# A change to a kernel

A Trainium2 kernel in raw Bass. Each change is traced through the code before it is run; then its result is given, and at the end why.

## The inputs

From the reference program:

~~~python
kernel_name = 'mk_cond_resid_d1_seqx_r2_4bcdfd'
_drawn_inputs = setup_inputs
def setup_inputs(seed: int=0):
    np.random.seed(seed)
    _w = jnp.asarray
    def _rec_inputs():
        import jax
        import jax.numpy as jnp
        _rk = jax.random.key(seed)
        x = 4.136e-05 + 0.9999 * jax.random.normal(jax.random.fold_in(_rk, 1), (32, 512, 512), jnp.float32)
        _lenS = 512 - jax.random.randint(jax.random.fold_in(_rk, 7), (32,), 0, max(1, 512 // 4) + 1, jnp.int32)
        _lenS2 = 512 - jax.random.randint(jax.random.fold_in(_rk, 8), (32,), 0, max(1, 512 // 4) + 1, jnp.int32)
        cond_1024 = -0.00608245 + 1.00131 * jax.random.normal(jax.random.fold_in(_rk, 11), (32, 512), jnp.float32)
        return (x, cond_1024)
    x, cond_1024 = _rec_inputs()
    def _L0_cond_setup():
        import jax, jax.numpy as jnp
        import numpy as np
        B, T, D_IN, V_IN, E = (64, 128, 512, 512, 512)
        key = jax.random.key(seed)
        ks = jax.random.split(key, 16)
        s = 0.01
        return {'video': jax.random.normal(ks[0], (B, V_IN), jnp.float32), 'seq': jax.random.normal(ks[1], (B, T, D_IN), jnp.float32), 'W_z': jax.random.normal(ks[2], (D_IN, E), jnp.float32) * s, 'U_z': jax.random.normal(ks[3], (E, E), jnp.float32) * s, 'C_z': jax.random.normal(ks[4], (V_IN, E), jnp.float32) * s, 'b_z': jnp.zeros((E,), jnp.float32), 'W_r': jax.random.normal(ks[5], (D_IN, E), jnp.float32) * s, 'U_r': jax.random.normal(ks[6], (E, E), jnp.float32) * s, 'C_r': jax.random.normal(ks[7], (V_IN, E), jnp.float32) * s, 'b_r': jnp.zeros((E,), jnp.float32), 'W': jax.random.normal(ks[8], (D_IN, E), jnp.float32) * s, 'U': jax.random.normal(ks[9], (E, E), jnp.float32) * s, 'C': jax.random.normal(ks[10], (V_IN, E), jnp.float32) * s, 'b': jnp.zeros((E,), jnp.float32)}
    _L0_cond_all = _L0_cond_setup()
    _L0_cond_in = {k: v for k, v in _L0_cond_all.items() if k in ('W_z', 'U_z', 'C_z', 'b_z', 'W_r', 'U_r', 'C_r', 'b_r', 'W', 'U', 'C', 'b')}
    del _L0_cond_all
    return {'x': x, 'cond_1024': cond_1024, 'L0_cond_W_z': _L0_cond_in['W_z'], 'L0_cond_U_z': _L0_cond_in['U_z'], 'L0_cond_C_z': _L0_cond_in['C_z'], 'L0_cond_b_z': _L0_cond_in['b_z'], 'L0_cond_W_r': _L0_cond_in['W_r'], 'L0_cond_U_r': _L0_cond_in['U_r'], 'L0_cond_C_r': _L0_cond_in['C_r'], 'L0_cond_b_r': _L0_cond_in['b_r'], 'L0_cond_W': _L0_cond_in['W'], 'L0_cond_U': _L0_cond_in['U'], 'L0_cond_C': _L0_cond_in['C'], 'L0_cond_b': _L0_cond_in['b']}
def setup_inputs(seed=0):
    import zlib
    import numpy as np
    out = dict(_drawn_inputs(seed))
    spreads = {'L0_cond_b_z': (0.0, 0.8), 'L0_cond_b_r': (0.0, 0.8), 'L0_cond_b': (0.0, 0.1)}
    factors = {'L0_cond_W_z': 3.823,
     'L0_cond_U_z': 8.0,
     'L0_cond_C_z': 4.656,
     'L0_cond_W_r': 8.0,
     'L0_cond_U_r': 8.0,
     'L0_cond_C_r': 8.0}
    for name, (base, spread) in spreads.items():
        noise = np.random.default_rng([zlib.crc32(name.encode()), seed]).standard_normal(out[name].shape)
        drawn = base * np.exp(spread * noise) if base else spread * noise
        out[name] = jnp.asarray(drawn.astype(out[name].dtype))
    for name, factor in factors.items():
        out[name] = (out[name] * factor).astype(out[name].dtype)
    return out
~~~

## The kernel

This version passes the check below.

~~~python
import concourse.bass as bass
from concourse import mybir
from contextlib import ExitStack
def conditioned_gru_residual_kernel(nc, x, cond, W_z, U_z, C_z, b_z, W_r, U_r, C_r, b_r, W_h, U_h, C_h, b_h, out):
    f32, f16, bf16, i32 = mybir.dt.float32, mybir.dt.float16, mybir.dt.bfloat16, mybir.dt.int32
    ALU, ACT, AX = mybir.AluOpType, mybir.ActivationFunctionType, mybir.AxisListType
    B, T, D = x.shape
    E = U_z.shape[1]
    P = 128
    J = P // B
    Q = P // B
    N = E // J
    G = 3
    R, Z, C = 0, 1, 2
    BANK = 512
    SET = 4
    BLOCK = 8
    BODY = 8
    BUFS = 4
    OUTS = 2
    STEPS = BLOCK * BODY
    PASSES = T // STEPS
    SLOTS = 4
    HALVES = 2
    PARTS = ((0, 0), (0, 1), (1, 0))
    GROUPS = Q * len(PARTS)
    BEFORE_C = 3
    POW = 14
    LEAST = 2.0 ** -60
    SETS = T // SET
    TOTAL_STEP, POWER_STEP, UP_STEP, DOWN_STEP = 0, 1, 2, 2
    SUM_STEP, WHOLE_STEP, HIGH_STEP, LOW_STEP, TURN_AHEAD = 1, 2, 3, 0, 3
    UZ = G
    SPLITS = (R, Z, C, UZ)
    assert D == E and J * N == E and Q * B == N and T % STEPS == 0
    x_rows = x.rearrange("b (n t) (j e) -> n j b t e", t=BLOCK, j=J)
    out_rows = out.rearrange("b (n t) (j e) -> n j b t e", t=BLOCK, j=J)
    ctx = ExitStack()
    with ctx:
        def sb(name, shape, dt=f32):
            return ctx.enter_context(nc.sbuf_tensor(name, shape, dt))
        def sem(name):
            return ctx.enter_context(nc.semaphore(name))
        u = sb("u", [P, G, Q, E])
        w_stage = sb("w_stage", [P, G, Q, E])
        w = [sb(n, [P, G, Q, E], f16) for n in ("w_hi", "w_lo")]
        uz = [sb(n, [P, Q, E], f16) for n in ("uz_hi", "uz_lo")]
        h_hi, h_lo = sb("h_hi", [P, N], f16), sb("h_lo", [P, N], f16)
        z_up, z_down, z_minus = sb("z_up", [P, 1]), sb("z_down", [P, 1]), sb("z_minus", [P, 1])
        c_w = sb("c_w", [P, G, Q, E])
        x_nat = [sb(f"x_nat{n}", [P, BLOCK, N]) for n in range(BUFS)]
        result = [sb(f"result{n}", [P, BLOCK, N]) for n in range(OUTS)]
        x_abs = sb("x_abs", [P, SET * N], bf16)
        x_sum = sb("x_sum", [P, 3])
        x_pow, x_up, x_down = ([sb(f"{n}{k}", [P, c]) for k in range(2)] for n, c in (("x_pow", 1), ("x_up", 1), ("x_down", G)))
        x_whole = sb("x_whole", [P, SET * N])
        x_parts = [sb(f"x_parts{k}", [P, SET * N, 2], f16) for k in range(2)]
        x_t = sb("x_t", [P, SET, N, 2], f16)
        row_sum, all_sum = sb("row_sum", [P, B]), sb("all_sum", [P, B])
        w_top, w_pow, w_up, w_down = (sb(n, [P, G + 1]) for n in ("w_top", "w_pow", "w_up", "w_down"))
        state = sb("state", [P, SLOTS, N])
        h_t = sb("h_t", [P, N])
        reset = sb("reset", [P, N])
        reset_t = sb("reset_t", [P, N])
        gate_r, gate_z, gate_c = sb("gate_r", [P, N]), sb("gate_z", [P, N]), sb("gate_c", [P, N])
        keep, kept, taken = sb("keep", [P, N]), sb("kept", [P, N]), sb("taken", [P, N])
        cond_nat = sb("cond_nat", [P, N])
        cond_t = sb("cond_t", [P, N])
        bias = sb("bias", [P, G, N])
        base = sb("base", [P, G, N])
        zeros = sb("zeros", [P, BANK], f16)
        banks = [ctx.enter_context(nc.psum_tensor(f"banks{k}", [P, G, BANK], f32)) for k in range(2)]
        p_bank = [ctx.enter_context(nc.psum_tensor(f"p_bank{k}", [P, BANK], f32)) for k in range(2)]
        def cell(k, g):
            return banks[k][:, g, 0:N]
        s_state_zero, s_zeros = sem("s_state_zero"), sem("s_zeros")
        s_cond_in, s_bias_in = sem("s_cond_in"), sem("s_bias_in")
        s_c_in, s_w_in, s_u_in = ([sem(f"{n}{g}") for g in range(G)] for n in ("s_c_in", "s_w_in", "s_u_in"))
        s_cond_t, s_base_mm, s_base, s_bits = sem("s_cond_t"), sem("s_base_mm"), sem("s_base"), sem("s_bits")
        x_in = [sem(f"x_in{n}") for n in range(BUFS)]
        result_out = [sem(f"result_out{n}") for n in range(OUTS)]
        s_row_sum, s_all_sum = sem("s_row_sum"), sem("s_all_sum")
        s_w_top, s_w_total, s_w_link, s_w_up, s_w_hi, s_w_lo = (
            sem(n) for n in ("s_w_top", "s_w_total", "s_w_link", "s_w_up", "s_w_hi", "s_w_lo"))
        h_hi_ready, h_lo_ready, s_z_scale = sem("h_hi_ready"), sem("h_lo_ready"), sem("s_z_scale")
        x_whole_ready, x_down_ready = sem("x_whole_ready"), sem("x_down_ready")
        x_summed, x_totaled, x_link, x_scaled = sem("x_summed"), sem("x_totaled"), sem("x_link"), sem("x_scaled")
        x_hi_ready, x_lo_ready, x_t_ready = sem("x_hi_ready"), sem("x_lo_ready"), sem("x_t_ready")
        seeded, projected = sem("seeded"), sem("projected")
        r_mm, z_mm, c_mm = sem("r_mm"), sem("z_mm"), sem("c_mm")
        r_gate, z_keep, z_gate, c_gate = sem("r_gate"), sem("z_keep"), sem("z_gate"), sem("c_gate")
        reset_ready, reset_t_ready = sem("reset_ready"), sem("reset_t_ready")
        kept_ready, taken_ready = sem("kept_ready"), sem("taken_ready")
        h_ready, h_t_ready, out_ready = sem("h_ready"), sem("h_t_ready"), sem("out_ready")
        def stage_of(g):
            return u[:, Z] if g == UZ else w_stage[:, g]
        def split_of(g, part_):
            return uz[part_][:] if g == UZ else w[part_][:, g]
        def half(a):
            return slice(N // HALVES * a, N // HALVES * (a + 1))
        def part(j):
            return slice(B * j, B * (j + 1))
        def cols(c):
            return slice(N * c, N * (c + 1))
        block = ctx.enter_context(nc.Block())
        @block.sync
        def _(sp):
            def load_x(n, j):
                for p in range(J):
                    sp.dma_start(x_nat[j][part(p)], x_rows[n, p]).then_inc(x_in[j], 16)
            def load_weights(tile, source, done):
                rows = source.rearrange("(j q s) e -> j s q e", j=J, q=Q)
                for p in range(J):
                    sp.dma_start(tile[part(p)], rows[p]).then_inc(done, 16)
            for p in range(J):
                sp.dma_start(cond_nat[part(p)], cond[:, cols(p)]).then_inc(s_cond_in, 16)
            load_x(0, 0)
            for g, m in enumerate((W_r, W_z, W_h)):
                load_weights(w_stage[:, g], m, s_w_in[g])
            load_weights(u[:, Z], U_z, s_u_in[Z])
            for g, b in enumerate((b_r, b_z, b_h)):
                for p in range(J):
                    sp.dma_start(bias[part(p), g], b[cols(p)].unsqueeze(0).to_broadcast([B, N])).then_inc(s_bias_in, 16)
            for g, c in enumerate((C_r, C_z, C_h)):
                load_weights(c_w[:, g], c, s_c_in[g])
            load_x(1, 1)
            load_weights(u[:, R], U_r, s_u_in[R])
            load_weights(u[:, C], U_h, s_u_in[C])
            for n in range(2, BUFS):
                load_x(n, n)
            def block_of_steps(i, j, last):
                n = i * BODY + j
                sp.wait_ge(out_ready, BLOCK * (n + 1) if last else sp.snap(BLOCK * n + BLOCK))
                if not (last and j >= BODY - BUFS):
                    load_x(n + BUFS, j % BUFS)
                for p in range(J):
                    sp.dma_start(out_rows[n, p], result[j % OUTS][part(p)]).then_inc(result_out[j % OUTS], 16)
            with nc.Fori(0, PASSES - 1, engines=[sp.engine], hint_back_edge=True) as i:
                for j in range(BODY):
                    block_of_steps(i, j, False)
            for j in range(BODY):
                block_of_steps(PASSES - 1, j, True)
            for n in range(OUTS):
                sp.wait_ge(result_out[n], 16 * J * (T // BLOCK // OUTS))
        @block.gpsimd
        def _(pool):
            nc.gpsimd.memset(state[:], 0.0).then_inc(s_state_zero, 1)
            nc.gpsimd.memset(h_t[:], 0.0).then_inc(s_state_zero, 1)
            nc.gpsimd.memset(zeros[:], 0.0).then_inc(s_zeros, 1)
            nc.gpsimd.memset(all_sum[:], 1.0).then_inc(s_all_sum, 1)
            nc.gpsimd.memset(row_sum[:], 0.0).then_inc(s_row_sum, 1)
            for p in range(J):
                pool.wait_ge(s_row_sum, p + 1)
                nc.gpsimd.affine_select(out=row_sum[:], in_=row_sum[:], compare_op=ALU.not_equal, fill=1.0, base=-B * p,
                                        pattern=[[-1, B]], channel_multiplier=1).then_inc(s_row_sum, 1)
            pool.wait_ge(s_state_zero, 2)
            pool.sem_inc(h_t_ready, HALVES)
            def rest_of_x(k, sets):
                pool.wait_ge(x_hi_ready, sets)
                nc.gpsimd.tensor_tensor(x_parts[k][:, :, 1], x_whole[:], x_parts[k][:, :, 0], ALU.subtract)\
                    .then_inc(x_lo_ready, 1)
            rest_of_x(0, 1)
            def step(i, tt, first, last):
                s = i * STEPS + tt
                j, t = divmod(tt, BLOCK)
                m = tt // SET + 1
                now = s + 1 if first or last else pool.snap(s + 1)
                pool.wait_ge(z_keep, now)
                nc.gpsimd.tensor_tensor(kept[:], keep[:], state[:, (tt - 1) % SLOTS], ALU.mult).then_inc(kept_ready, 1)
                if tt % SET == LOW_STEP and not (last and m == STEPS // SET):
                    sets = i * (STEPS // SET) + (m + 1)
                    rest_of_x(m % 2, sets if first or last else pool.snap(sets))
                o = j % OUTS
                if t == 0 and (j >= OUTS or not first):
                    pool.wait_ge(result_out[o], 16 * J * (i * (BODY // OUTS) + j // OUTS))
                pool.wait_ge(h_ready, HALVES * (s + 1) if first or last else pool.snap(HALVES * s + HALVES))
                nc.gpsimd.tensor_tensor(result[o][:, t], x_nat[j % BUFS][:, t], state[:, tt % SLOTS], ALU.add)\
                    .then_inc(out_ready, 1)
            for tt in range(STEPS):
                step(0, tt, True, False)
            with nc.Fori(1, PASSES - 1, engines=[pool.engine], hint_back_edge=True) as i:
                for tt in range(STEPS):
                    step(i, tt, False, False)
            for tt in range(STEPS):
                step(PASSES - 1, tt, False, True)
        @block.tensor
        def _(pe):
            def product(out, turned, weights, first=False, halves=None):
                for q in range(Q):
                    if halves is not None and q % (Q // HALVES) == 0:
                        pe.wait_ge(*halves[q * HALVES // Q])
                    for j in range(J):
                        last = nc.tensor.matmul(out[part(j)], turned[:, part(q)], weights[:, q, cols(j)],
                                                start=first and q == 0, stop=q == Q - 1, skip_group_check=True)
                return last
            def project(k, c, g0, g1):
                for f in range(g0, g1):
                    q, (a, b) = f // len(PARTS), PARTS[f % len(PARTS)]
                    for j in range(J):
                        last = nc.tensor.matmul(p_bank[k][part(j), 0:G * N], x_t[:, c, part(q), a],
                                                w[b][:, :, q, cols(j)], start=f == 0, stop=f == GROUPS - 1,
                                                skip_group_check=True)
                    if f == GROUPS - 1:
                        last.then_inc(projected, 1)
            def total(out, ones, of):
                for j in range(J):
                    last = nc.tensor.matmul(out[part(j)], ones[:], of, start=True, stop=True, skip_group_check=True)
                return last
            def total_x(k, c, of, sets):
                pe.wait_ge(x_summed, sets)
                total(p_bank[k][:, G * N + c:G * N + c + 1], row_sum, x_sum[:, of:of + 1]).then_inc(x_totaled, 1)
            def update_product(out, now):
                pe.wait_ge(h_hi_ready, now)
                for a, b in PARTS:
                    if a == 1:
                        pe.wait_ge(h_lo_ready, now)
                    for q in range(Q):
                        for j in range(J):
                            last = nc.tensor.matmul(out[part(j)], (h_hi, h_lo)[a][:, part(q)], uz[b][:, q, cols(j)],
                                                    start=False, stop=q == Q - 1, skip_group_check=True)
                return last
            pe.wait_ge(s_row_sum, J + 1)
            for m in range(2):
                total_x(1, m, 1 + m, m + 1)
            pe.wait_ge(s_all_sum, 1)
            for m, g in enumerate(SPLITS):
                pe.wait_ge(s_w_top, m + 1)
                total(banks[0][:, Z, m:m + 1], all_sum, w_top[:, g:g + 1]).then_inc(s_w_total, 1)
                pe.wait_ge(s_w_up, m + 1)
            pe.wait_ge(s_w_hi, G)
            pe.wait_ge(s_w_lo, G)
            for s in range(2):
                pe.wait_ge(x_t_ready, s + 1)
                project(s, s, 0, GROUPS)
            pe.wait_ge(s_cond_t, 1)
            for g in range(G):
                pe.wait_ge(s_c_in[g], 16 * J)
                product(cell(1, g), cond_t, c_w[:, g], first=True).then_inc(s_base_mm, 1)
            pe.wait_ge(s_zeros, 1)
            pe.wait_ge(s_base, G)
            for k in range(2):
                for g in range(G):
                    nc.tensor.matmul(banks[k][:, g], zeros[:, 0:P], zeros[:], start=True, stop=True).then_inc(s_bits, 1)
            pe.wait_ge(s_w_hi, G + 1)
            pe.wait_ge(s_w_lo, G + 1)
            for g in range(G):
                pe.wait_ge(s_u_in[g], 16 * J)
            def step(m, c, last):
                s = m * SET + c
                k = c % 2
                fill = not (last and s >= T - 2)
                def count(v):
                    return v if last else pe.snap(v)
                now = count(s + 1)
                halves = [count(HALVES * s + (a + 1)) for a in range(HALVES)]
                pe.wait_ge(seeded, now)
                product(cell(k, R), h_t, u[:, R], halves=[(h_t_ready, a) for a in halves]).then_inc(r_mm, 1)
                update_product(cell(k, Z), now).then_inc(z_mm, 1)
                if fill:
                    if c == TOTAL_STEP and not (last and m >= SETS - 2):
                        total_x(TOTAL_STEP % 2, 0, 0, count(m + 3))
                    pe.wait_ge(x_t_ready, count(s + 3))
                    project(k, (c + 2) % SET, 0, BEFORE_C)
                product(cell(k, C), reset_t, u[:, C], halves=[(reset_t_ready, a) for a in halves]).then_inc(c_mm, 1)
                if fill:
                    project(k, (c + 2) % SET, BEFORE_C, GROUPS)
            with pe.Fori(0, SETS - 2) as m:
                for c in range(SET):
                    step(m, c, False)
            for m in range(SETS - 2, SETS):
                for c in range(SET):
                    step(m, c, True)
        @block.scalar
        def _(act):
            def set_of(m):
                return x_nat[m // 2 % BUFS][:, m % 2 * SET:(m % 2 + 1) * SET]
            def sum_x(m, c):
                nc.scalar.activation(x_abs[:], set_of(m), ACT.Abs, accum_out=x_sum[:, c:c + 1]).then_inc(x_summed, 1)
            def whole_x(m):
                nc.scalar.activation(x_whole[:], set_of(m), ACT.Copy, scale=x_up[m % 2][:]).then_inc(x_whole_ready, 1)
            def high_x(m):
                nc.scalar.activation(x_parts[m % 2][:, :, 0], set_of(m), ACT.Copy, scale=x_up[m % 2][:])\
                    .then_inc(x_hi_ready, 1)
            act.wait_ge(x_in[0], 16 * J)
            sum_x(0, 1)
            act.wait_ge(x_summed, 1)
            sum_x(1, 2)
            act.wait_ge(x_scaled, 1)
            whole_x(0)
            high_x(0)
            act.wait_ge(x_scaled, 2)
            act.wait_ge(x_lo_ready, 1)
            whole_x(1)
            high_x(1)
            for m, g in enumerate(SPLITS):
                act.wait_ge(s_w_up, m + 1)
                nc.scalar.activation(split_of(g, 0), stage_of(g), ACT.Copy, scale=w_up[:, g:g + 1]).then_inc(s_w_hi, 1)
            act.wait_ge(x_in[1], 16 * J)
            act.wait_ge(x_summed, 2)
            sum_x(2, 0)
            act.wait_ge(s_z_scale, 1)
            def step(i, tt, last):
                s = i * STEPS + tt
                k = tt % 2
                now = s + 1 if last else act.snap(s + 1)
                act.wait_ge(h_t_ready, HALVES * (s + 1) if last else act.snap(HALVES * s + HALVES))
                nc.scalar.activation(h_hi[:], h_t[:], ACT.Copy, scale=2.0 ** POW).then_inc(h_hi_ready, 1)
                act.wait_ge(r_mm, now)
                nc.scalar.activation(gate_r[:], cell(k, R), ACT.Sigmoid).then_inc(r_gate, 1)
                act.wait_ge(z_mm, now)
                nc.scalar.activation(keep[:], cell(k, Z), ACT.Sigmoid, scale=z_minus[:]).then_inc(z_keep, 1)
                nc.scalar.activation(gate_z[:], cell(k, Z), ACT.Sigmoid, scale=z_down[:]).then_inc(z_gate, 1)
                act.wait_ge(c_mm, now)
                nc.scalar.activation(gate_c[:], cell(k, C), ACT.Tanh).then_inc(c_gate, 1)
                def count(v):
                    return v if last else act.snap(v)
                def more(sets):
                    return not (last and tt // SET + sets >= STEPS // SET)
                m, t = divmod(tt, SET)
                now_m = i * (STEPS // SET) + m
                if t == SUM_STEP and more(3):
                    act.wait_ge(x_totaled, count(now_m + 3))
                    if (m + 3) % 2 == 0:
                        b, u_ = divmod((m + 3) // 2, BUFS)
                        act.wait_ge(x_in[u_], count(16 * J * (i * (BODY // BUFS) + b + 1)))
                    sum_x(m + 3, 0)
                if t == WHOLE_STEP and more(2):
                    act.wait_ge(x_scaled, count(now_m + 3))
                    act.wait_ge(x_lo_ready, count(now_m + 2))
                    whole_x(m + 2)
                if t == HIGH_STEP and more(2):
                    act.wait_ge(x_t_ready, count(SET * (now_m + 1)))
                    high_x(m + 2)
            with nc.Fori(0, PASSES - 1, engines=[act.engine], hint_back_edge=True) as i:
                for tt in range(STEPS):
                    step(i, tt, False)
            for tt in range(STEPS):
                step(PASSES - 1, tt, True)
        @block.vector
        def _(dve):
            V = nc.vector
            links = [0]
            def link(op):
                op.then_inc(s_w_link, 1)
                links[0] += 1
                dve.wait_ge(s_w_link, links[0])
            def up_of(out, power, pow_=POW):
                return V.tensor_scalar(out.bitcast(i32), power.bitcast(i32), -1.0, float((254 + pow_) << 23),
                                       ALU.mult, ALU.add)
            def exponent_of(out, power):
                return V.tensor_scalar(out.bitcast(i32), power.bitcast(i32), 0x7F800000, None, ALU.bitwise_and)
            def power_x(k, total, m, count):
                dve.wait_ge(x_totaled, count(m + 1))
                exponent_of(x_pow[k][:], total).then_inc(x_link, 1)
            def up_x(k, m, count):
                dve.wait_ge(x_link, count(2 * m + 1))
                V.tensor_scalar(x_pow[k][:], x_pow[k][:], LEAST, None, ALU.max).then_inc(x_link, 1)
                dve.wait_ge(x_link, count(2 * m + 2))
                up_of(x_up[k][:], x_pow[k][:]).then_inc(x_scaled, 1)
            def scale_down(k):
                V.tensor_scalar(x_down[k][:], w_down[:, 0:G], x_pow[k][:], None, ALU.mult).then_inc(x_down_ready, 1)
            def turn_x(k, c, sets):
                dve.wait_ge(x_lo_ready, sets)
                V.transpose(x_t[:, c].rearrange("p n a -> p (n a)").bitcast(i32),
                            x_parts[k][:, cols(c)].rearrange("p n a -> p (n a)").bitcast(i32)).then_inc(x_t_ready, 1)
            def seed(k, d, gates):
                for g in gates:
                    last = V.scalar_tensor_tensor(cell(k, g), p_bank[k][:, cols(g)], x_down[d][:, g:g + 1], base[:, g],
                                                  ALU.mult, ALU.add)
                    if g == C:
                        last.then_inc(seeded, 1)
            def top_of_w(m):
                g = SPLITS[m]
                dve.wait_ge((s_u_in[Z] if g == UZ else s_w_in[g]), 16 * J)
                V.tensor_reduce(w_top[:, g:g + 1], stage_of(g), AX.XY, ALU.max, apply_absolute_value=True)\
                    .then_inc(s_w_top, 1)
                dve.wait_ge(s_w_total, m + 1)
                power = w_pow[:, g:g + 1]
                link(V.tensor_copy(power, banks[0][:, Z, m:m + 1]))
                link(exponent_of(power, power))
                link(V.tensor_scalar(power, power, LEAST, None, ALU.max))
                up_of(w_up[:, g:g + 1], power).then_inc(s_w_up, 1)
                link(V.tensor_scalar(w_down[:, g:g + 1], power, 2.0 ** (-2 * POW), None, ALU.mult))
            def rest_of_w(m):
                g = SPLITS[m]
                dve.wait_ge(s_w_hi, m + 1)
                flat = [t.rearrange("p q e -> p (q e)") for t in (split_of(g, 1), stage_of(g), split_of(g, 0))]
                V.scalar_tensor_tensor(flat[0], flat[1], w_up[:, g:g + 1], flat[2], ALU.mult, ALU.subtract)\
                    .then_inc(s_w_lo, 1)
            def scales_of_z():
                link(V.tensor_copy(z_down[:], w_down[:, UZ:UZ + 1]))
                link(V.tensor_scalar(z_minus[:], z_down[:], -1.0, None, ALU.mult))
                link(up_of(z_up[:], w_pow[:, UZ:UZ + 1], 2 * POW))
                link(V.tensor_scalar(base[:, Z], base[:, Z], z_up[:], None, ALU.mult))
                dve.sem_inc(s_z_scale, 1)
            dve.wait_ge(s_cond_in, 16 * J)
            V.transpose(cond_t[:], cond_nat[:]).then_inc(s_cond_t, 1)
            dve.wait_ge(x_totaled, 2)
            for m in range(2):
                power_x(m, p_bank[1][:, G * N + m:G * N + m + 1], m, int)
                up_x(m, m, int)
            for c in range(TURN_AHEAD):
                turn_x(0, c, 1)
            top_of_w(0)
            for m in range(1, G + 1):
                top_of_w(m)
                rest_of_w(m - 1)
            rest_of_w(G)
            dve.wait_ge(s_bias_in, 16 * J * G)
            for g in range(G):
                dve.wait_ge(s_base_mm, g + 1)
                V.tensor_tensor(base[:, g], cell(1, g), bias[:, g], ALU.add).then_inc(s_base, 1)
            dve.wait_ge(s_base, G)
            scales_of_z()
            link(V.tensor_scalar(w_down[:, Z:Z + 1], w_down[:, Z:Z + 1], z_up[:], None, ALU.mult))
            scale_down(0)
            dve.wait_ge(s_bits, 2 * G)
            dve.wait_ge(x_down_ready, 1)
            dve.wait_ge(projected, 1)
            seed(0, 0, range(G))
            def step(i, tt, last):
                s = i * STEPS + tt
                m, t = divmod(tt, SET)
                now_m = i * (STEPS // SET) + m
                old, new = state[:, (tt - 1) % SLOTS], state[:, tt % SLOTS]
                def count(v):
                    return v if last else dve.snap(v)
                now = count(s + 1)
                def more(sets):
                    return not (last and m + sets >= STEPS // SET)
                ahead = (tt + 1) % 2, (tt + 1) // SET % 2
                if not (last and tt == STEPS - 1):
                    if t == SET - 1:
                        dve.wait_ge(x_down_ready, count(now_m + 2))
                    dve.wait_ge(projected, count(s + 2))
                    seed(*ahead, (R,))
                dve.wait_ge(h_hi_ready, now)
                V.scalar_tensor_tensor(h_lo[:], h_t[:], 2.0 ** POW, h_hi[:], ALU.mult, ALU.subtract)\
                    .then_inc(h_lo_ready, 1)
                if t == POWER_STEP and more(2):
                    power_x(m % 2, p_bank[TOTAL_STEP % 2][:, G * N:G * N + 1], now_m + 2, count)
                if t == UP_STEP and more(2):
                    up_x(m % 2, now_m + 2, count)
                if t == DOWN_STEP and more(1):
                    scale_down((m + 1) % 2)
                dve.wait_ge(r_gate, now)
                for a in range(HALVES):
                    ready = count(HALVES * s + (a + 1))
                    V.tensor_tensor(reset[:, half(a)], gate_r[:, half(a)], old[:, half(a)], ALU.mult).then_inc(reset_ready, 1)
                    dve.wait_ge(reset_ready, ready)
                    V.transpose(reset_t[:, half(a)], reset[:, half(a)]).then_inc(reset_t_ready, 1)
                if not (last and tt == STEPS - 1):
                    seed(*ahead, (Z, C))
                dve.wait_ge(kept_ready, now)
                if not (last and tt >= STEPS - TURN_AHEAD):
                    ahead_m, c = divmod(tt + TURN_AHEAD, SET)
                    turn_x(ahead_m % 2, c, count(i * (STEPS // SET) + (ahead_m + 1)))
                dve.wait_ge(c_gate, now)
                V.tensor_tensor(taken[:], gate_c[:], gate_z[:], ALU.mult).then_inc(taken_ready, 1)
                dve.wait_ge(taken_ready, now)
                for a in range(HALVES):
                    ready = count(HALVES * s + (a + 1))
                    V.tensor_tensor(new[:, half(a)], taken[:, half(a)], kept[:, half(a)], ALU.add).then_inc(h_ready, 1)
                    dve.wait_ge(h_ready, ready)
                    V.transpose(h_t[:, half(a)], new[:, half(a)]).then_inc(h_t_ready, 1)
            with nc.Fori(0, PASSES - 1, engines=[dve.engine], hint_back_edge=True) as i:
                for tt in range(STEPS):
                    step(i, tt, False)
            for tt in range(STEPS):
                step(PASSES - 1, tt, True)
_INS = ["x", "cond_1024", "L0_cond_W_z", "L0_cond_U_z", "L0_cond_C_z", "L0_cond_b_z", "L0_cond_W_r", "L0_cond_U_r",
        "L0_cond_C_r", "L0_cond_b_r", "L0_cond_W", "L0_cond_U", "L0_cond_C", "L0_cond_b"]
def kernel(**inputs):
    import numpy as _np
    import concourse.bacc as _bacc
    from concourse import mybir as _mybir
    from concourse.bass_utils import run_bass_kernel_spmd as _run
    nc = _bacc.Bacc("TRN2", target_bir_lowering=False, num_devices=1)
    arrays, args = {}, []
    for name in _INS:
        a = _np.ascontiguousarray(inputs[name])
        arrays[f"in_{name}_dram"] = a
        args.append(nc.dram_tensor(f"in_{name}_dram", a.shape, _mybir.dt.from_np(a.dtype), kind="ExternalInput").ap())
    shape = inputs["x"].shape
    args.append(nc.dram_tensor("out_dram", shape, _mybir.dt.float32, kind="ExternalOutput").ap())
    conditioned_gru_residual_kernel(nc, *args)
    r = _run(nc, [arrays], core_ids=[0])
    return r.results[0]["out_dram"]
~~~

## The check

Each version is built for the chip and then run in the instruction-level simulator with its race detector on. The run must end, and the outputs must be finite and agree with the reference within bounds. A version can fail by a data race, a semaphore race, a deadlock, NaN or inf, wrong values, a read of memory that it has not written, or a refusal by the build. The simulator fills memory that was never written with NaN and refuses most reads of bytes that still belong to an earlier tile.

## Change 1, to the kernel above

~~~diff
--- before.py
+++ after.py
@@ -28,8 +28,8 @@
     POW = 14
     LEAST = 2.0 ** -60
     SETS = T // SET
-    TOTAL_STEP, POWER_STEP, UP_STEP, DOWN_STEP = 0, 1, 2, 2
-    SUM_STEP, WHOLE_STEP, HIGH_STEP, LOW_STEP, TURN_AHEAD = 1, 2, 3, 0, 3
+    TOTAL_STEP, POWER_STEP, DOWN_STEP = 0, 1, 2
+    SUM_STEP, WHOLE_STEP, HIGH_STEP, TURN_AHEAD = 0, 1, 2, 3
     UZ = G
     SPLITS = (R, Z, C, UZ)
     assert D == E and J * N == E and Q * B == N and T % STEPS == 0
@@ -53,7 +53,8 @@
         x_abs = sb("x_abs", [P, SET * N], bf16)
         x_sum = sb("x_sum", [P, 3])
         x_pow, x_up, x_down = ([sb(f"{n}{k}", [P, c]) for k in range(2)] for n, c in (("x_pow", 1), ("x_up", 1), ("x_down", G)))
-        x_whole = sb("x_whole", [P, SET * N])
+        x_whole = [sb(f"x_whole{k}", [P, SET * N]) for k in range(2)]
+        table = sb("table", [P, 1])
         x_parts = [sb(f"x_parts{k}", [P, SET * N, 2], f16) for k in range(2)]
         x_t = sb("x_t", [P, SET, N, 2], f16)
         row_sum, all_sum = sb("row_sum", [P, B]), sb("all_sum", [P, B])
@@ -126,6 +127,7 @@
             load_x(1, 1)
             load_weights(u[:, R], U_r, s_u_in[R])
             load_weights(u[:, C], U_h, s_u_in[C])
+            sp.wait_ge(s_u_in[C], 16 * J)
             for n in range(2, BUFS):
                 load_x(n, n)
             def block_of_steps(i, j, last):
@@ -155,21 +157,23 @@
                                         pattern=[[-1, B]], channel_multiplier=1).then_inc(s_row_sum, 1)
             pool.wait_ge(s_state_zero, 2)
             pool.sem_inc(h_t_ready, HALVES)
-            def rest_of_x(k, sets):
-                pool.wait_ge(x_hi_ready, sets)
-                nc.gpsimd.tensor_tensor(x_parts[k][:, :, 1], x_whole[:], x_parts[k][:, :, 0], ALU.subtract)\
-                    .then_inc(x_lo_ready, 1)
-            rest_of_x(0, 1)
+            def rest_of_x(k, part_of):
+                return nc.gpsimd.tensor_tensor(x_parts[k][:, part_of, 1], x_whole[k][:, part_of], x_parts[k][:, part_of, 0],
+                                               ALU.subtract)
+            pool.wait_ge(x_hi_ready, 1)
+            rest_of_x(0, slice(0, SET * N)).then_inc(x_lo_ready, SET)
             def step(i, tt, first, last):
                 s = i * STEPS + tt
                 j, t = divmod(tt, BLOCK)
-                m = tt // SET + 1
+                m, c = tt // SET + 1, tt % SET
                 now = s + 1 if first or last else pool.snap(s + 1)
                 pool.wait_ge(z_keep, now)
                 nc.gpsimd.tensor_tensor(kept[:], keep[:], state[:, (tt - 1) % SLOTS], ALU.mult).then_inc(kept_ready, 1)
-                if tt % SET == LOW_STEP and not (last and m == STEPS // SET):
-                    sets = i * (STEPS // SET) + (m + 1)
-                    rest_of_x(m % 2, sets if first or last else pool.snap(sets))
+                if not (last and m == STEPS // SET):
+                    if c == 0:
+                        sets = i * (STEPS // SET) + (m + 1)
+                        pool.wait_ge(x_hi_ready, sets if first or last else pool.snap(sets))
+                    rest_of_x(m % 2, cols(c)).then_inc(x_lo_ready, 1)
                 o = j % OUTS
                 if t == 0 and (j >= OUTS or not first):
                     pool.wait_ge(result_out[o], 16 * J * (i * (BODY // OUTS) + j // OUTS))
@@ -241,13 +245,20 @@
             for k in range(2):
                 for g in range(G):
                     nc.tensor.matmul(banks[k][:, g], zeros[:, 0:P], zeros[:], start=True, stop=True).then_inc(s_bits, 1)
+            pe.wait_ge(seeded, 1)
+            pe.sem_inc(r_mm, 1)
+            pe.sem_inc(z_mm, 1)
+            pe.sem_inc(c_mm, 1)
+            pe.wait_ge(x_t_ready, 3)
+            project(0, 2, 0, GROUPS)
+            total_x(TOTAL_STEP % 2, 0, 0, 3)
             pe.wait_ge(s_w_hi, G + 1)
             pe.wait_ge(s_w_lo, G + 1)
             for g in range(G):
                 pe.wait_ge(s_u_in[g], 16 * J)
-            def step(m, c, last):
-                s = m * SET + c
-                k = c % 2
+            def step(m, tt, last):
+                s = m * SET + tt
+                c, k = tt % SET, tt % 2
                 fill = not (last and s >= T - 2)
                 def count(v):
                     return v if last else pe.snap(v)
@@ -257,19 +268,18 @@
                 product(cell(k, R), h_t, u[:, R], halves=[(h_t_ready, a) for a in halves]).then_inc(r_mm, 1)
                 update_product(cell(k, Z), now).then_inc(z_mm, 1)
                 if fill:
-                    if c == TOTAL_STEP and not (last and m >= SETS - 2):
-                        total_x(TOTAL_STEP % 2, 0, 0, count(m + 3))
+                    if c == TOTAL_STEP and not (last and m + tt // SET >= SETS - 2):
+                        total_x(TOTAL_STEP % 2, 0, 0, count(m + (tt // SET + 3)))
                     pe.wait_ge(x_t_ready, count(s + 3))
                     project(k, (c + 2) % SET, 0, BEFORE_C)
                 product(cell(k, C), reset_t, u[:, C], halves=[(reset_t_ready, a) for a in halves]).then_inc(c_mm, 1)
                 if fill:
                     project(k, (c + 2) % SET, BEFORE_C, GROUPS)
             with pe.Fori(0, SETS - 2) as m:
-                for c in range(SET):
-                    step(m, c, False)
-            for m in range(SETS - 2, SETS):
-                for c in range(SET):
-                    step(m, c, True)
+                for tt in range(1, SET + 1):
+                    step(m, tt, False)
+            for s in range(SET * (SETS - 2) + 1, T):
+                step(s // SET, s % SET, True)
         @block.scalar
         def _(act):
             def set_of(m):
@@ -277,7 +287,7 @@
             def sum_x(m, c):
                 nc.scalar.activation(x_abs[:], set_of(m), ACT.Abs, accum_out=x_sum[:, c:c + 1]).then_inc(x_summed, 1)
             def whole_x(m):
-                nc.scalar.activation(x_whole[:], set_of(m), ACT.Copy, scale=x_up[m % 2][:]).then_inc(x_whole_ready, 1)
+                nc.scalar.activation(x_whole[m % 2][:], set_of(m), ACT.Copy, scale=x_up[m % 2][:]).then_inc(x_whole_ready, 1)
             def high_x(m):
                 nc.scalar.activation(x_parts[m % 2][:, :, 0], set_of(m), ACT.Copy, scale=x_up[m % 2][:])\
                     .then_inc(x_hi_ready, 1)
@@ -289,7 +299,6 @@
             whole_x(0)
             high_x(0)
             act.wait_ge(x_scaled, 2)
-            act.wait_ge(x_lo_ready, 1)
             whole_x(1)
             high_x(1)
             for m, g in enumerate(SPLITS):
@@ -326,12 +335,13 @@
                     sum_x(m + 3, 0)
                 if t == WHOLE_STEP and more(2):
                     act.wait_ge(x_scaled, count(now_m + 3))
-                    act.wait_ge(x_lo_ready, count(now_m + 2))
+                    act.wait_ge(x_lo_ready, count(SET * now_m + SET))
                     whole_x(m + 2)
                 if t == HIGH_STEP and more(2):
-                    act.wait_ge(x_t_ready, count(SET * (now_m + 1)))
+                    act.wait_ge(x_t_ready, count(SET * now_m + SET))
                     high_x(m + 2)
             with nc.Fori(0, PASSES - 1, engines=[act.engine], hint_back_edge=True) as i:
+                nc.scalar.activation(table[:], z_minus[:], ACT.Sigmoid)
                 for tt in range(STEPS):
                     step(i, tt, False)
             for tt in range(STEPS):
@@ -352,9 +362,10 @@
             def power_x(k, total, m, count):
                 dve.wait_ge(x_totaled, count(m + 1))
                 exponent_of(x_pow[k][:], total).then_inc(x_link, 1)
-            def up_x(k, m, count):
+            def least_x(k, m, count):
                 dve.wait_ge(x_link, count(2 * m + 1))
                 V.tensor_scalar(x_pow[k][:], x_pow[k][:], LEAST, None, ALU.max).then_inc(x_link, 1)
+            def up_x(k, m, count):
                 dve.wait_ge(x_link, count(2 * m + 2))
                 up_of(x_up[k][:], x_pow[k][:]).then_inc(x_scaled, 1)
             def scale_down(k):
@@ -398,9 +409,10 @@
             dve.wait_ge(x_totaled, 2)
             for m in range(2):
                 power_x(m, p_bank[1][:, G * N + m:G * N + m + 1], m, int)
+                least_x(m, m, int)
                 up_x(m, m, int)
             for c in range(TURN_AHEAD):
-                turn_x(0, c, 1)
+                turn_x(0, c, SET)
             top_of_w(0)
             for m in range(1, G + 1):
                 top_of_w(m)
@@ -439,8 +451,6 @@
                     .then_inc(h_lo_ready, 1)
                 if t == POWER_STEP and more(2):
                     power_x(m % 2, p_bank[TOTAL_STEP % 2][:, G * N:G * N + 1], now_m + 2, count)
-                if t == UP_STEP and more(2):
-                    up_x(m % 2, now_m + 2, count)
                 if t == DOWN_STEP and more(1):
                     scale_down((m + 1) % 2)
                 dve.wait_ge(r_gate, now)
@@ -449,12 +459,16 @@
                     V.tensor_tensor(reset[:, half(a)], gate_r[:, half(a)], old[:, half(a)], ALU.mult).then_inc(reset_ready, 1)
                     dve.wait_ge(reset_ready, ready)
                     V.transpose(reset_t[:, half(a)], reset[:, half(a)]).then_inc(reset_t_ready, 1)
+                if t == POWER_STEP and more(2):
+                    least_x(m % 2, now_m + 2, count)
                 if not (last and tt == STEPS - 1):
                     seed(*ahead, (Z, C))
+                if t == POWER_STEP and more(2):
+                    up_x(m % 2, now_m + 2, count)
                 dve.wait_ge(kept_ready, now)
                 if not (last and tt >= STEPS - TURN_AHEAD):
                     ahead_m, c = divmod(tt + TURN_AHEAD, SET)
-                    turn_x(ahead_m % 2, c, count(i * (STEPS // SET) + (ahead_m + 1)))
+                    turn_x(ahead_m % 2, c, count(s + (TURN_AHEAD + 1)))
                 dve.wait_ge(c_gate, now)
                 V.tensor_tensor(taken[:], gate_c[:], gate_z[:], ALU.mult).then_inc(taken_ready, 1)
                 dve.wait_ge(taken_ready, now)
~~~

### Trace

1. Hunks in order.
- Constants: UP_STEP and LOW_STEP go; SUM/WHOLE/HIGH become 0/1/2.
- `x_whole` becomes two buffers; `table` [P,1] is new.
- SP waits for `s_u_in[C]` before loading blocks 2 and 3.
- Pool: the low half is made one 128-column slice per step; `x_lo_ready` counts slices.
- PE: step 0 is replaced by `sem_inc` on `r_mm`, `z_mm`, `c_mm`, then `project(0, 2, ...)` and `total_x(0, 0, 0, 3)`. The loop runs tt = 1..4 and the tail starts at step 505.
- ACT: `whole_x` picks a buffer; one prologue wait goes; the loop waits count slices; a Sigmoid into `table` is added.
- DVE: `least_x` is split from `up_x`, both now in POWER_STEP; `turn_x` waits on slices.

2. Constants: J=4, Q=4, N=128, SET=4, STEPS=64, PASSES=8, SETS=128. `x_whole` grows by 2 KiB per partition. The large tiles are `u`, `w_stage` and `c_w` at 24 KiB each, `w` 24, `uz` 8, `x_nat` 16, `result` 8 and `x_parts` 4. These and the small tiles stay well under the roughly 208 KiB of usable SBUF.

3. Slices. Pool's prologue adds 4 to `x_lo_ready`. Pool step s adds one, for the columns of step s+4, so the count is s+5 after it. DVE step s turns the columns of step s+3 and waits for `s + (TURN_AHEAD + 1)` = s+4, which Pool step s-1 supplies. At s=0 the wait is 4, already met. At s=508 it is 512, and Pool makes 4 + 508 = 512. This closes without a cycle.

4. Can `whole_x(m+2)` overwrite `x_whole[m%2]` too soon? It waits `SET * now_m + SET`, exactly all slices of set m; at m=0 that is 4. `high_x(m+2)` waits `x_t_ready` for 4m+4, reached in DVE step 4m, which covers every turn of set m. The removed prologue wait guarded the single `x_whole`; set 1 now has its own buffer. Closed.

5. `table` is written only by ACT and never read. Its source `z_minus` is written before `s_z_scale`, for which ACT waits before the loop. SP's wait on `s_u_in[C]` depends only on DMAs already queued. Both close.

6. Skipped step 0: `h_t` is zero, so U contributes nothing, and the three incs follow `pe.wait_ge(seeded, 1)`, which follows all three seeds. `has_written` is already set by the zeros matmuls before `s_bits`, so later `start=False` products still add to seeds. Values are kept.

7. DVE power chain. `power_x` at step 4m+1 adds one to `x_link`, making 2(m+2)+1; `least_x` waits for that and raises it to 2(m+2)+2, on which `up_x` waits. ACT's `whole_x` in that step comes after `c_mm`, and DVE issues `up_x` before waiting for `c_gate`. No cycle there.

8. Prologue order on PE: `project(0, 2, ...)` raises `projected` to 3, and only then `total_x` writes column 384 of `p_bank[0]`. Can DVE read that bank meanwhile? DVE step 1 waits `projected` >= s+2 = 3 and runs `seed(*ahead, (R,))`, reading columns 0..127 of `p_bank[0]`. The wait on `x_totaled` (`power_x`) comes after this seed. So nothing orders the four total matmuls against that read. The bytes differ but the bank and quadrants are the same, which the Trainium skill's PSUM page calls a collision between TensorE and VectorE. In the old step the total came before the project, so `projected` covered it. Whether the two overlap depends on whether DVE is already waiting when the project ends. A possible bank conflict stands.

9. PE loop bounds. `pe.Fori(0, SETS - 2)` runs m = 0..125 (the end is exclusive, as ACT's `Fori(0, PASSES - 1)` followed by pass 7 shows). Steps are 4m+tt: 1..4 on the first trip, 501..504 on the last. The tail is `range(505, 512)`. No step is lost or doubled.

10. Totals in that loop. At tt=4, c = 0, so `total_x(..., count(m + (tt // SET + 3)))` waits for `x_summed` >= m+4. First trip: step 4 waits 4, given by `sum_x(3, 0)` in ACT step 0. Middle, m=60: step 244 waits 64, given by the sum of set 63 in ACT step 240. Last trip, m=125: step 504 waits 129.

11. Is there a 129th sum? ACT's prologue makes three (sets 0, 1, 2). In the loops each t=0 with `more(3)` makes one, for set m+3. In the last pass `more(3)` needs local m + 3 < 16, so local m stops at 12, which is set 127. The total is 128 sums for sets 0..127.

12. Does the guard skip step 504? It is `not (last and m + tt // SET >= SETS - 2)`. There 125 + 1 = 126 meets the bound, but `last` is False inside the `Fori`, so the total is emitted for every trip. In the old loop c=0 belonged to m <= 125, waiting at most 128; step 504 was in the unrolled tail with `last` True and was skipped. The shifted loop moved it inside.

13. Consequence: at step 504 PE stops at `x_summed >= 129`, before `product(cell(k, C), ...)`. `c_mm` stays at 504, ACT waits for 505, DVE waits for `c_gate`, Pool for `h_ready`, SP for `out_ready`. No engine can issue another sum.

14. Weighing: the wait for 129 cannot be met on any schedule. The bank overlap of step 8 comes much earlier in the run, but depends on timing and on how the detector treats different columns of one bank. The certain fault ranks first: the forecast is a hang near the end of the sequence, with a PSUM bank conflict as the main alternative.

Verdict before the run: it deadlocks (chance of passing: 3 in 100).

### Result

The version failed with a data race.

~~~text
PsumBankConflict: PSUM bank conflict (core 0): DVE READ(p_bank0) and the earlier PE WRITE(p_bank0) both use PSUM bank 6, partitions 0-31, and nothing orders them: the earlier instruction is PE instruction #223 and engine DVE is only synchronized with PE instructions through #222.
Prior Instruction I-2255 :  PE Matmult wait:S[x_summed]>=3 out=[dt.float32@p_bank0_set+384:[[512, 32], [1, 1]]] in=[dt.float32@x_sum_set:[[3, 128], [1, 1]], dt.float32@row_sum_set:[[32, 128], [1, 32]]] start_tensor_calc=True stop_tensor_calc=True tile_size=(128, 32) tile_position=(0, 0) 
Current Instruction I-5778 : DVE TensorScalarPtr wait:S[projected]>=R[DVE_tmp_5775] out=[dt.float32@banks0_set:[[1536, 128], [1, 128]]] in=[dt.float32@p_bank0_set:[[512, 128], [1, 128]], dt.float32@x_down0_set:[[3, 128], [1, 1]], dt.float32@base_set:[[384, 128], [1, 128]]] op0=AluOpType.mult reverse0=False op1=AluOpType.add reverse1=False apply_transpose=False is_tensor_scalar_addr=False is_scalar_tensor_tensor=True is_tensor_tensor_scan=False negate_second_output=False 
~~~

## Trying a fix

Step 8 found this: I-2255, the prologue total waiting `x_summed`>=3, writes `p_bank0`+384 as PE #223, while I-5778's `projected` wait covers only #222. Total must precede project. Steps 10-13 show a second fault: the loop's step 504 needs sum 129, so its guarded tail must start earlier.

~~~diff
--- before.py
+++ after.py
@@ -251,6 +251,6 @@
             pe.sem_inc(c_mm, 1)
             pe.wait_ge(x_t_ready, 3)
+            total_x(TOTAL_STEP % 2, 0, 0, 3)
             project(0, 2, 0, GROUPS)
-            total_x(TOTAL_STEP % 2, 0, 0, 3)
             pe.wait_ge(s_w_hi, G + 1)
             pe.wait_ge(s_w_lo, G + 1)
@@ -276,8 +276,8 @@
                 if fill:
                     project(k, (c + 2) % SET, BEFORE_C, GROUPS)
-            with pe.Fori(0, SETS - 2) as m:
+            with pe.Fori(0, SETS - 3) as m:
                 for tt in range(1, SET + 1):
                     step(m, tt, False)
-            for s in range(SET * (SETS - 2) + 1, T):
+            for s in range(SET * (SETS - 3) + 1, T):
                 step(s // SET, s % SET, True)
         @block.scalar
~~~

With the total first, `projected` >= 3 covers both writes; project's `start` clears bits, not column 384. The total's `x_summed` wait is met by ACT before any loop step, so no cycle arises. The loop now ends at step 500, which waits for sum 128; steps 501 to 511 are unrolled, and the guard skips 504 and 508. The remaining risk is a third ordering fault in the moved schedule that the early stop hid. Chance of passing: 88 in 100.

The patched version passed the check.

The run shows that the check finds no unordered pair in the patched version and that the sequence ends; the patched version was not run on a chip. The patch cures the race. The loop hunks were not tested alone, and the hang was only traced. The loop gives up its last trip: steps 501 to 504 are unrolled. A DVE wait for `x_totaled` >= 3 before step 1's R seed would also order the pair, so the total need not precede the project.

## Why change 1 failed

The deciding rule, in both the message and the Trainium skill's PSUM page, is bank by 32-partition quadrant. In the passing kernel step 0 issued the total before its project, so `projected` covered both. The loop's rule: a guard that tests `last` skips nothing inside the `Fori`.

On a chip the pair is a hazard: an actual overlap raises `PSUM_COLLISION` and may give wrong data.

The trace in hindsight. Step 8 found the pair. Step 14 went wrong: it called the overlap dependent "on timing and on how the detector treats different columns" and put the hang first. The check fails a version for two conflicting accesses that nothing orders, and step 8 had shown that nothing orders these two, so actual overlap is not needed. The columns were settled too, by the page that step 8 cites. The read is in step 1 and the hang in step 504, so the race is met first.

The hang of steps 9 to 13 recounts correctly: 3 + 7*16 + 13 = 128 sums against a wait for 129. It was never seen in a run, as the race ended the failing one. In the patched version the loop stops at m = 124, whose step 500 waits for 128, and step 504 meets the guard in the tail with 126 + 0.

To carry over. When a PE write into a shared PSUM bank moves past the matmul whose increment releases a reader, check that reader's wait against the moved write by bank and quadrant, not by columns. Rank an unordered pair met early above a hang met hundreds of steps later.
